# A change to a kernel

A Trainium2 kernel in raw Bass for eight cores. Each change is traced through the code before it is run; then its result is given, and at the end why.

## The inputs

From the reference program:

~~~python
kernel_name = 'mk_sandwich_d1_jaxref_4096_d950ae'
def setup_inputs(seed: int = 0):
    np.random.seed(seed)
    _w = jnp.asarray
    def _L0_attn_setup():
        import jax, jax.numpy as jnp
        import numpy as np
        NUM_HEADS = 32
        NUM_KV_HEADS = 8
        HEAD_DIM = 128
        HIDDEN = 4096
        B, L = (2, 4096)
        def _phi(x):
            return jax.nn.elu(x) + 1.0
        key = jax.random.key(seed)
        ks = jax.random.split(key, 9)
        s = 1.0 / np.sqrt(HIDDEN)
        return {'hidden_states': jax.random.normal(ks[0], (B, L, HIDDEN), jnp.float32), 'Wq': jax.random.normal(ks[1], (HIDDEN, HIDDEN), jnp.float32) * s, 'bq': jnp.zeros((HIDDEN,), jnp.float32), 'Wk': jax.random.normal(ks[2], (NUM_KV_HEADS * HEAD_DIM, HIDDEN), jnp.float32) * s, 'bk': jnp.zeros((NUM_KV_HEADS * HEAD_DIM,), jnp.float32), 'Wv': jax.random.normal(ks[3], (NUM_KV_HEADS * HEAD_DIM, HIDDEN), jnp.float32) * s, 'bv': jnp.zeros((NUM_KV_HEADS * HEAD_DIM,), jnp.float32), 'Wo': jax.random.normal(ks[4], (HIDDEN, HIDDEN), jnp.float32) * s, 'bo': jnp.zeros((HIDDEN,), jnp.float32)}
    _L0_attn_in = _L0_attn_setup()
    def _L0_ffn_setup():
        import jax, jax.numpy as jnp
        import numpy as np
        _TRIPLES = [(1, 2, 3), (1, 4, 5), (1, 7, 6), (2, 4, 6), (2, 5, 7), (3, 4, 7), (3, 6, 5)]
        def _oct_struct():
            S = np.zeros((8, 8, 8), np.float32)
            S[0, 0, 0] = 1.0
            for i in range(1, 8):
                S[0, i, i] = 1.0
                S[i, 0, i] = 1.0
                S[i, i, 0] = -1.0
            for a, b, c in _TRIPLES:
                for x, y, z in ((a, b, c), (b, c, a), (c, a, b)):
                    S[x, y, z] = 1.0
                    S[y, x, z] = -1.0
            return jnp.asarray(S)
        S_OCT = _oct_struct()
        N_EMBD = 4096
        HIDDEN = 10928
        def ternary_dequant(W):
            scale = jnp.mean(jnp.abs(W))
            Wq = scale * jnp.clip(jnp.round(W / scale), -1.0, 1.0)
            return W + jax.lax.stop_gradient(Wq - W)
        def oct_ternary_linear(xp, W):
            Wq = ternary_dequant(W)
            M = jnp.einsum('jik,jod->koid', S_OCT, Wq)
            return jnp.einsum('...id,koid->...ko', xp, M)
        key = jax.random.key(seed)
        k1, k2, k3, k4 = jax.random.split(key, 4)
        B, T = (2, 2048)
        d8, h8 = (N_EMBD // 8, HIDDEN // 8)
        std_in = 1.0 / np.sqrt(N_EMBD)
        std_h = 1.0 / np.sqrt(HIDDEN)
        return {'x': jax.random.normal(k1, (B, T, N_EMBD), jnp.float32), 'w_gate': jax.random.normal(k2, (8, h8, d8), jnp.float32) * std_in, 'w_up': jax.random.normal(k3, (8, h8, d8), jnp.float32) * std_in, 'w_down': jax.random.normal(k4, (8, d8, h8), jnp.float32) * std_h}
    _L0_ffn_in = _L0_ffn_setup()
    _d = {
        "L0_attn_hidden_states": _L0_attn_in["hidden_states"],
        "L0_attn_Wq": _L0_attn_in["Wq"],
        "L0_attn_bq": _L0_attn_in["bq"],
        "L0_attn_Wk": _L0_attn_in["Wk"],
        "L0_attn_bk": _L0_attn_in["bk"],
        "L0_attn_Wv": _L0_attn_in["Wv"],
        "L0_attn_bv": _L0_attn_in["bv"],
        "L0_attn_Wo": _L0_attn_in["Wo"],
        "L0_attn_bo": _L0_attn_in["bo"],
        "L0_ffn_w_gate": _L0_ffn_in["w_gate"],
        "L0_ffn_w_up": _L0_ffn_in["w_up"],
        "L0_ffn_w_down": _L0_ffn_in["w_down"],
    }
    _x0 = _d["L0_attn_hidden_states"]
    _d["L0_attn_hidden_states"] = jax.random.normal(jax.random.fold_in(jax.random.key(seed), 1), (4, 2048, 4096), dtype=_x0.dtype)
    del _x0
    return _d
~~~

## The kernel

This version passes the check below. Parts that the changes do not touch are left out, as marked.

~~~python
import contextlib
import numpy as np
import concourse.bass as bass
import concourse.mybir as mybir
from concourse.bass_utils import run_bass_kernel_spmd
F32 = mybir.dt.float32
I32 = mybir.dt.int32
BF16 = mybir.dt.bfloat16
AF = mybir.ActivationFunctionType
ALU = mybir.AluOpType
AX = mybir.AxisListType
SEQ, OWN, D, DKV = (2048, 1024, 4096, 1024)
H8, D8 = (1366, 512)
NOC = 11
# ... lines 15 to 22 left out
NU = 768
def _oct_singles():
    TR = [(1, 2, 3), (1, 4, 5), (1, 7, 6), (2, 4, 6), (2, 5, 7), (3, 4, 7), (3, 6, 5)]
    S = np.zeros((8, 8, 8), int)
    S[0, 0, 0] = 1
    for i in range(1, 8):
        S[0, i, i] = 1
        S[i, 0, i] = 1
        S[i, i, 0] = -1
    for a, b, c in TR:
        for x, y, z in ((a, b, c), (b, c, a), (c, a, b)):
            S[x, y, z] = 1
            S[y, x, z] = -1
    out = [[] for _ in range(8)]
    for k in range(8):
        sk = -1 if k == 0 else 1
        for j in range(8):
            for i in range(8):
                if S[j, i, k] != 0 and S[j, i, k] * sk < 0:
                    out[k].append((i, j))
    return out
SINGLES = _oct_singles()
assert [len(s) for s in SINGLES] == [1, 3, 3, 3, 3, 3, 3, 3]
def _kv_steps():
    out = []
    nw = 0
    for g in range(4):
# ... lines 50 to 67 stand in the diff
                nw += 1
        assert len(kinds) <= len(secs)
        out += [(s, k[0], k[1], k[2]) for s, k in zip(secs, kinds)]
    assert nw == 132
    return out
KVSTEP = _kv_steps()
KV_AT = {s[0]: b for b, s in enumerate(KVSTEP)}
STAT_SEC = {g: max(s[0] for s in KVSTEP if s[1] == 'S' and s[2] == g) + 1 for g in (1, 2, 3)}
STAT_AT = {v: g for g, v in STAT_SEC.items()}
def _prep_secs():
    ok = [u for u in range(262, 640) if not (u > 390 and u <= 513 and u % 16 in (0, 1, 15))]
    return [ok[i * len(ok) // 132] for i in range(132)]
PSEC = _prep_secs()
# ... lines 81 to 87 stand in the diff
    gu = {}
    for n in range(4 * LN_SLOTS):
# ... lines 90 to 95 stand in the diff
    seq = []
    for r in range(8):
        seq.append(('H', r, r))
        seq += plain[2 * r:2 * r + 2]
    seq.append((0, 0, 0))
    seq += plain[16:]
    assert len(seq) == 30
# ... lines 103 to 105 left out
DH = []
for _k, _i, _j in DSEQ:
    _w = _j if _k == 'H' else 8 + _j
    _h = _i if _k == 'H' else 8 + _i
    if _w not in DW:
# ... lines 111 to 116 stand in the diff
    return p[1] if p[0] == 'H' else 8 + p[1]
DW_LAST = {w: max(n for n, p in enumerate(DSEQ) if _w_of(p) == w) for w in DW}
DH_LAST = {h: max(n for n, p in enumerate(DSEQ) if _h_of(p) == h) for h in DH}
DK_FIRST = {k: min(n for n, p in enumerate(DSEQ) if p[0] == k) for k in range(8)}
DK_LAST = {k: max(n for n, p in enumerate(DSEQ) if p[0] == k) for k in range(8)}
DH_POS = {r: DSEQ.index(('H', r, r)) for r in range(8)}
def build_program():
# ... lines 124 to 144 left out
    wt_d = dint('wt', [2, NOC, 128, 4, 16, 128], BF16)
    dwt_d = dint('dwt', [16, 128, NOC, 512], BF16)
    hb_d = dint('hb', [8, 16, 128, NOC, 256], BF16)
    def sb(name, shape, dt, kb):
        return nc.alloc_sbuf_tensor_at(name, shape, dt, offset=SB0 + int(kb * KB))
# ... lines 150 to 152 left out
    ST = sb('ST', [128, 16, 1024], F32, 64)
    RAW = sb('RAW', [128, 4, 1024], F32, 128)
    WH = sb('WH', [128, 5, 1024], BF16, 144)
    WL = sb('WL', [128, 5, 1024], BF16, 154)
    BG = sb('BG', [128, 3, 1024], F32, 164)
# ... lines 158 to 164 stand in the diff
    VTH = sb('VTH', [128, 2, 4, 129], BF16, 198)
    VTL = sb('VTL', [128, 2, 4, 129], BF16, 200.0625)
    PR = sb('PR', [128, 2, 1024], F32, 164)
    PX = sb('PX', [128, 2, 16, 128], BF16, 172)
# ... lines 169 to 184 left out
    WT = sb('WT', [128, 2, 4, 16, 128], BF16, 112)
# ... lines 186 to 200 left out
    SM = sb('SM', [128, 160], F32, 205.625)
    bq_c = SM[:, 0:32]
    bq1_c = SM[:, 32:64]
    MVs = SM[:, 64:72].rearrange('p (t c) -> p t c', c=2)
# ... lines 205 to 212 left out
    SCP = SM[:, 108:111]
    SCN = SM[:, 112:115]
    NMR = SM[:, 116:117]
    C2 = SM[:, 117:118]
# ... lines 217 to 223 stand in the diff
    cst_in = sem('cst_in')
    x_in = [sem(f'x_in{i}') for i in range(16)]
    XT0, HP0 = 32, 96
    raw_in = [sem(f'raw_in{i}') for i in range(4)]
# ... lines 228 to 239 left out
    wt_in = [sem(f'wt_in{i}') for i in range(2)]
# ... lines 241 to 246 left out
    w_hi, w_lo, w_mm, blk_mm = sem('w_hi'), sem('w_lo'), sem('w_mm'), sem('blk_mm')
    bn, aggr, rsq, dg, mr_mm, mr_cp = sem('bn'), sem('aggr'), sem('rsq'), sem('dg'), sem('mr_mm'), sem('mr_cp')
    c_sub, c_mul, c_hi, c_lo = sem('c_sub'), sem('c_mul'), sem('c_hi'), sem('c_lo')
    absum, abtot, th_mm, thc = sem('absum'), sem('abtot'), sem('th_mm'), sem('thc')
    z_add, k_min, k_exp, k_phi, k_hi, k_lo, v_hi, v_lo = (sem('z_add'), sem('k_min'), sem('k_exp'), sem('k_phi'),
                                                         sem('k_hi'), sem('k_lo'), sem('v_hi'), sem('v_lo'))
# ... lines 253 to 260 left out
    fill_mm, had_ev, wht, pl_add, silu, hmul = sem('fill_mm'), sem('had_ev'), sem('wht'), sem('pl_add'), sem('silu'), sem('hmul')
# ... lines 262 to 271 left out
    def bg_done(b):
        _, kind, g, i = KVSTEP[b]
        if kind == 'S':
            return bn, 32 * g + 2 * i + 2
        if kind == 'W':
# ... lines 277 to 290 left out
    def sp_raw(e, u):
        if u >= 4:
            e.wait_ge(w_lo, u - 3)
        e.dma_start(out=RAW[:, u % 4], in_=wsrc(u)).then_inc(raw_in[u % 4], 16)
    def sp_bg(e, b):
        sec, kind, g, i = KVSTEP[b]
# ... lines 297 to 299 left out
        if kind == 'S':
            row = (1024, 1536, 512, 0)[g] + (i // 4) * 128
            src = x_d[row:row + 128, (i % 4) * 1024:(i % 4 + 1) * 1024]
        elif kind == 'C':
# ... lines 304 to 306 left out
        e.dma_start(out=BG[:, b % 3], in_=src).then_inc(bg_in[b % 3], 16)
# ... lines 308 to 337 left out
    def sp_attn(e):
        e.dma_start(out=IDN[:], in_=id_d).then_inc(cst_in, 16)
        e.dma_start(out=bq_c, in_=bq_d).then_inc(cst_in, 16)
        for i in range(16):
            row = 1024 + (i // 4) * 128
            e.dma_start(out=ST[:, i], in_=x_d[row:row + 128, (i % 4) * 1024:(i % 4 + 1) * 1024]).then_inc(x_in[i], 16)
        for u in range(4):
            sp_raw(e, u)
        for j in range(16):
            e.wait_ge(bn, 2 * j + 2)
            e.dma_start(out=ST[:, j], in_=xf_d[0, j]).then_inc(x_in[j], 16)
        for u in range(4, 7):
            sp_raw(e, u)
        for u in range(NU):
            if u + 7 < NU:
                sp_raw(e, u + 7)
            if u < 256 and u % 16 == 3:
                blk = u // 16
                if blk >= 1:
                    e.wait_ge(z_add, 4 * blk)
                e.dma_start(out=BB[:], in_=bkv_d[blk % 4]).then_inc(bb_in, 16)
            if u + 2 in KV_AT:
                sp_bg(e, KV_AT[u + 2])
# ... lines 361 to 376 left out
            if u - 1 in PREP_AT:
                i = PREP_AT[u - 1]
                e.wait_ge(p_w, 6 * i + 6)
                if i < 88:
                    oc, lay, dcc = i // 8, (i // 4) % 2, i % 4
                    e.dma_start(out=wt_d[lay, oc, :, dcc], in_=PX[:, i % 2]).then_inc(px_out[i % 2], 16)
                else:
                    hc, q = divmod(i - 88, 4)
# ... lines 385 to 408 left out
            if u == 700:
                for i in range(2):
                    e.wait_ge(px_out[i], 16 * 66)
                e.dma_start(out=WT[:, 0], in_=wt_d[0, 0]).then_inc(wt_in[0], 16)
# ... lines 413 to 427 stand in the diff
            if n % 22 == 21 and q < 3 and 1 <= f <= 4:
                if f == 1:
                    e.wait_ge(xo_out, 16 * 8 * (q + 2))
                e.wait_ge(fill_mm, F)
                sp_xt(e, q + 1, 2 * f - 2)
# ... lines 433 to 439 stand in the diff
                lay, oc = (n + 1) % 2, ((n + 1) % 22) // 2
                e.dma_start(out=WT[:, (n + 1) % 2], in_=wt_d[lay, oc]).then_inc(wt_in[(n + 1) % 2], 16)
            if f == 6 and n >= 2 and n % 2 == 0:
                sp_h_out(e, n // 2 - 1)
            if F - 2 in LN_GU:
                tau, slot = LN_GU[F - 2]
                sp_ln(e, tau, slot, False)
                if slot >= 12 and slot % 4 == 0:
# ... lines 448 to 455 stand in the diff
        for tt in range(2):
            e.dma_start(out=hb_d[2 * q + tt].rearrange('v p o x -> p v o x')[:, :, oc, :],
                        in_=GH[:, :, tt].rearrange('p v h t -> p v (h t)')).then_inc(h_out, 16)
    def sp_dw(e, t, l):
        n = t * 16 + l
        if n >= 4:
            tp, lp = divmod(n - 4, 16)
            e.wait_ge(dn_mm, 30 * tp + DW_LAST[DW[lp]] + 1)
        e.dma_start(out=DWR[:, n % 4], in_=dwt_d[DW[l]]).then_inc(dw_in[n % 4], 16)
    def sp_dh(e, t, h):
        e.wait_ge(h_out, 32 * NOC * (t // 2 + 1))
        if h < 8:
            n = t * 8 + h
            if n >= 2:
                tp, r = divmod(n - 2, 8)
                e.wait_ge(dn_mm, 30 * tp + DH_LAST[r] + 1)
            e.dma_start(out=HR[:, n % 2], in_=hb_d[t, h].rearrange('p o (h t) -> p o h t', h=2)).then_inc(hr_in[n % 2], 16)
        else:
            i = h - 8
            if t >= 2:
                e.wait_ge(dn_mm, 30 * (t - 2) + DH_LAST[h] + 1)
            e.dma_start(out=hp(t % 2, i), in_=hb_d[t, h].rearrange('p o (h t) -> p o h t', h=2)).then_inc(x_in[t % 2 * 8 + i], 16)
    def sp_x_out(e, t):
        e.wait_ge(d_x, 4 * t + 4)
        e.dma_start(out=out_d[t * 128:t * 128 + 128, :], in_=DX[:]).then_inc(out_out, 16)
# ... lines 481 to 487 stand in the diff
                h, w = _h_of(p), _w_of(p)
                if (t, h) not in seen_h:
                    seen_h.add((t, h))
                    sp_dh(e, t, h)
                if (t, w) not in seen_w:
                    seen_w.add((t, w))
# ... lines 494 to 508 left out
    def act_hi(e, u):
        e.wait_ge(raw_in[u % 4], 16 * (u // 4 + 1))
        if u >= 5:
            e.wait_ge(w_mm, u - 4)
        e.activation(out=WH[:, u % 5], in_=RAW[:, u % 4], func=AF.Copy).then_inc(w_hi, 1)
    def act_c_hi(e, g, j, src):
        n = 16 * g + j
        e.wait_ge(c_mul, n + 1)
        if g == 1:
            e.wait_ge(c_lo, 16)
        if g >= 2:
            e.wait_ge(w_mm, 64 * (g - 1))
        if g == 3 and j == 0:
            e.wait_ge(w_mm, 128)
        e.activation(out=A[g % 2][:, 2 * j:2 * j + 2, 0, :], in_=src.rearrange('p (c t) -> p c t', c=2), func=AF.Copy).then_inc(c_hi, 1)
    def act_mr(e, g, i):
        e.wait_ge(mr_mm, 2 * g + i + 1)
        if g >= 1:
            e.wait_ge(c_lo, 16 * g)
        e.activation(out=MR[:, i], in_=PS[:, 7], func=AF.Copy).then_inc(mr_cp, 1)
    def act_kv_evict(e, blk):
        if blk % 2 == 0:
            for t in range(4):
                n = blk // 2 * 4 + t
                e.wait_ge(k_min, n + 1)
                e.activation(out=P1[:], in_=P1[:], func=AF.Exp).then_inc(k_exp, 1)
# ... lines 535 to 541 stand in the diff
    def act_v_hi(e, blk, t):
        n = blk // 2 * 4 + t
        e.wait_ge(z_add, blk * 4 + t + 1)
        if n >= 2:
# ... lines 546 to 552 stand in the diff
            src = LO if slot == 2 else LX
            e.wait_ge(ln_nm, k + 1)
            for c in range(4):
                e.activation(out=LO[:, c * 1024:c * 1024 + 1024], in_=src[:, c * 1024:c * 1024 + 1024], func=AF.Identity,
                             bias=NMR, scale=RY[:, 0:1]).then_inc(ln_ap, 1)
        if slot >= 9 and slot % 4 == 1:
            m = 4 * tau + (slot - 9) // 4
            for b in range(2):
# ... lines 561 to 563 left out
                e.activation(out=SG[:, 4 * b:4 * b + 4], in_=PS[:, b].rearrange('p (i t) -> p i t', i=4), func=AF.Copy).then_inc(ln_sg, 1)
            e.wait_ge(ln_sg, 2 * m + 2)
            e.wait_ge(xo_out, 16 * m)
            e.activation(out=XO[:, 8:16, 0, :], in_=SG[:], func=AF.Copy, scale=-16.0).then_inc(ln_ph, 1)
        if slot >= 12 and slot % 4 == 0:
            m = 4 * tau + (slot - 12) // 4
            e.wait_ge(ln_w, 6 * m + 6)
            e.activation(out=XO[:, 0:8, 0, :], in_=SG2[:], func=AF.Copy).then_inc(ln_hh, 1)
# ... lines 572 to 587 stand in the diff
                act_v_hi(e, u // 16 - 1, 2)
                act_v_hi(e, u // 16 - 1, 3)
            if u - 2 in STAT_AT:
# ... lines 591 to 599 stand in the diff
                    e.activation(out=KVH[:, 3 * b:3 * b + nh], in_=PS[:, 4 + b, 0:nh * 129].rearrange('p (h v) -> p h v', h=nh)[:, :, 0:128],
                                 func=AF.Copy).then_inc(kvt_hi, 1)
            if q_head(u, 0):
                s, m = q_head(u, 0)
# ... lines 604 to 611 left out
                e.activation(out=QH[:, n % 2], in_=QP3[:], func=AF.Copy).then_inc(q_hi, 1)
            if q_head(u, 3):
# ... lines 614 to 618 left out
                    e.wait_ge(xs_out, 256)
                    e.wait_ge(w_mm, 256)
                e.activation(out=A0[:, m, 0, :], in_=PS[:, 2 + n % 2], func=AF.Copy, scale=RC[:, m // 4:m // 4 + 1]).then_inc(at_hi, 1)
            if u in LN_AT:
# ... lines 623 to 629 stand in the diff
                    e.wait_ge(wht, 6 * (n - 1))
                    if n % 2 == 1:
                        e.wait_ge(h_hl, n // 2)
                if n == 1 and f == 0:
                    for t in range(4):
                        e.wait_ge(o_out[t], 16 * 16)
# ... lines 636 to 645 stand in the diff
                act_ln(e, *LN_GU[F])
        act_h_plain(e, 43)
        act_h_had(e, 43)
    def act_silu(e, n):
        e.wait_ge(pl_add, 4 * n + 4)
        e.activation(out=GG[:, 0:1], in_=GF[:, 0:1], func=AF.Silu, scale=SCN[:, 0:1]).then_inc(silu, 1)
        e.activation(out=GG[:, 1:8], in_=GF[:, 1:8], func=AF.Silu, scale=SCP[:, 0:1]).then_inc(silu, 1)
    def act_h_plain(e, g):
        e.wait_ge(hmul, 2 * g + 2)
        e.wait_ge(h_out, 32 * g)
        e.activation(out=GH[:, 8:16, :, 0, :], in_=GF[:].rearrange('p k (a t) -> p k a t', a=2), func=AF.Copy, scale=-16.0).then_inc(h_ph, 1)
    def act_h_had(e, g):
        e.wait_ge(h_w, 6 * g + 6)
        e.activation(out=GH[:, 0:8, :, 0, :], in_=GE[1][:].rearrange('p k (a t) -> p k a t', a=2), func=AF.Copy).then_inc(h_hh, 1)
    def act_down(e):
        for t in range(8):
            for r in range(8):
# ... lines 663 to 667 left out
                e.activation(out=DE[:, r], in_=PS[:, 0], func=AF.Copy).then_inc(d_ev, 1)
# ... lines 669 to 671 left out
    def dve_lo(e, u):
        e.wait_ge(w_hi, u + 1)
        e.tensor_tensor(out=WL[:, u % 5], in0=RAW[:, u % 4], in1=WH[:, u % 5], op=ALU.subtract).then_inc(w_lo, 1)
    def dve_rsqrt(e, s_, n, var, scale, w):
        ve, y, t = VE[:, 0:w], RY[:, 0:w], RT[:, 0:w]
        e.tensor_scalar(out=ve, in0=var, scalar1=scale, scalar2=EPS_LN, op0=ALU.mult, op1=ALU.add).then_inc(s_, 1)
        e.wait_ge(s_, n + 1)
        e.tensor_scalar(out=t.bitcast(I32), in0=ve.bitcast(I32), scalar1=1, scalar2=None, op0=ALU.arith_shift_right).then_inc(s_, 1)
        e.wait_ge(s_, n + 2)
        e.tensor_tensor(out=y.bitcast(I32), in0=MAG[:, 0:w].bitcast(I32), in1=t.bitcast(I32), op=ALU.subtract).then_inc(s_, 1)
        for i in range(3):
            k = n + 3 + 4 * i
            e.wait_ge(s_, k)
            e.tensor_tensor(out=t, in0=y, in1=y, op=ALU.mult).then_inc(s_, 1)
            e.wait_ge(s_, k + 1)
            e.tensor_tensor(out=t, in0=t, in1=ve, op=ALU.mult).then_inc(s_, 1)
            e.wait_ge(s_, k + 2)
            e.tensor_scalar(out=t, in0=t, scalar1=-0.5, scalar2=1.5, op0=ALU.mult, op1=ALU.add).then_inc(s_, 1)
            e.wait_ge(s_, k + 3)
            e.tensor_tensor(out=y, in0=y, in1=t, op=ALU.mult).then_inc(s_, 1)
    def dve_bn(e, g, i, src):
        if g >= 1:
            e.wait_ge(aggr, 4 * g)
        for h in range(2):
            e.bn_stats(out=BNS[:, i // 4, (i % 4) * 2 + h], in_=src[:, h * 512:h * 512 + 512]).then_inc(bn, 1)
    def dve_stat(e, g):
# ... lines 698 to 711 stand in the diff
        for t in range(4):
            e.tensor_scalar(out=DG[:, t * 128:t * 128 + 128], in0=IDN[:], scalar1=RY[:, t:t + 1], scalar2=None, op0=ALU.mult).then_inc(dg, 1)
    def dve_c(e, g, j, src):
        n = 16 * g + j
        s3 = src.rearrange('p (c t) -> p c t', c=2)
        e.wait_ge(mr_cp, 2 * g + 2)
        for c in range(2):
            e.tensor_tensor(out=s3[:, c], in0=s3[:, c], in1=MR[:, 0], op=ALU.subtract).then_inc(c_sub, 1)
# ... lines 720 to 722 left out
    def dve_c_lo(e, g, j, src):
        n = 16 * g + j
        e.wait_ge(c_hi, n + 1)
        e.tensor_tensor(out=A[g % 2][:, 2 * j:2 * j + 2, 1, :], in0=src.rearrange('p (c t) -> p c t', c=2),
                        in1=A[g % 2][:, 2 * j:2 * j + 2, 0, :], op=ALU.subtract).then_inc(c_lo, 1)
    def dve_z(e, blk, t):
        if t < 3:
            e.wait_ge(blk_mm, 3 * blk + t + 1)
# ... lines 731 to 770 stand in the diff
            dve_v_lo(e, blk, 0)
            dve_z(e, blk, 2)
            dve_v_lo(e, blk, 1)
            dve_z(e, blk, 3)
    def dve_prep(e, i):
# ... lines 776 to 786 left out
        e.scalar_tensor_tensor(out=t8, in0=raw, scalar=TH[:, lay:lay + 1], in1=PA[:], op0=ALU.is_gt, op1=ALU.subtract).then_inc(p_t, 1)
        e.wait_ge(p_t, i + 1)
        e.tensor_tensor(out=PB[:, 0:4], in0=t8[:, 0:4], in1=t8[:, 4:8], op=ALU.add).then_inc(p_w, 1)
        e.tensor_tensor(out=PB[:, 4:8], in0=t8[:, 0:4], in1=t8[:, 4:8], op=ALU.subtract).then_inc(p_w, 1)
# ... lines 791 to 793 left out
        e.tensor_tensor(out=a4[:, :, 0], in0=b4[:, :, 0], in1=b4[:, :, 1], op=ALU.add).then_inc(p_w, 1)
        e.tensor_tensor(out=a4[:, :, 1], in0=b4[:, :, 0], in1=b4[:, :, 1], op=ALU.subtract).then_inc(p_w, 1)
# ... lines 796 to 798 left out
        e.tensor_tensor(out=x2[:, :, 0], in0=a2[:, :, 0], in1=a2[:, :, 1], op=ALU.add).then_inc(p_w, 1)
        e.tensor_tensor(out=x2[:, :, 1], in0=a2[:, :, 0], in1=a2[:, :, 1], op=ALU.subtract).then_inc(p_w, 1)
    def dve_level(e, s_, n, dst, src, lev):
# ... lines 802 to 806 left out
        e.tensor_tensor(out=dv[:, :, 0], in0=sv[:, :, 0], in1=sv[:, :, 1], op=ALU.add).then_inc(s_, 1)
        e.tensor_tensor(out=dv[:, :, 1], in0=sv[:, :, 0], in1=sv[:, :, 1], op=ALU.subtract).then_inc(s_, 1)
    def dve_ln(e, tau, slot):
        if slot in (0, 1, 5, 6):
# ... lines 811 to 823 left out
            if h:
                e.wait_ge(ln_bn, 8 * k + 8)
                e.bn_aggr(out=MVs[:, 0], in_=BNS[:, 0].rearrange('p a b -> p (a b)')).then_inc(ln_ag, 1)
# ... lines 827 to 829 left out
                dve_rsqrt(e, ln_rs, 15 * k, MVs[:, 0, 1:2], 1.0, 1)
                e.wait_ge(ln_rs, 15 * k + 15)
                e.scalar_tensor_tensor(out=NMR, in0=MVs[:, 0, 0:1], scalar=-1.0, in1=RY[:, 0:1], op0=ALU.mult, op1=ALU.mult).then_inc(ln_nm, 1)
        if slot in (3, 4):
# ... lines 834 to 836 left out
            for c in range(2 * (slot - 3), 2 * (slot - 3) + 2):
                e.tensor_tensor(out=LX[:, c * 1024:c * 1024 + 1024], in0=LX[:, c * 1024:c * 1024 + 1024], in1=LO[:, c * 1024:c * 1024 + 1024],
                                op=ALU.add).then_inc(ln_add, 1)
        if slot >= 10:
            m = 4 * tau + (slot - 10) // 4
            if slot % 4 == 2:
                e.wait_ge(ln_ph, m + 1)
                e.scalar_tensor_tensor(out=XO[:, 8:16, 1, :], in0=SG[:], scalar=-16.0, in1=XO[:, 8:16, 0, :], op0=ALU.mult,
                                       op1=ALU.subtract).then_inc(ln_pl, 1)
# ... lines 846 to 852 left out
        if slot >= 12 and slot % 4 == 0:
            m = 4 * tau + (slot - 12) // 4
            e.wait_ge(ln_hh, m + 1)
            e.tensor_tensor(out=XO[:, 0:8, 1, :], in0=SG2[:], in1=XO[:, 0:8, 0, :], op=ALU.subtract).then_inc(ln_hl, 1)
    def dve_o_evict(e, s, cb):
        n = s * 8 + cb
        for t in range(4):
# ... lines 860 to 864 left out
            e.tensor_tensor(out=OS[t][:], in0=PS[:, 4 + t], in1=BO[n % 2][:], op=ALU.add).then_inc(o_ev, 1)
    def dve_attn(e):
        for i in range(16):
            e.wait_ge(x_in[i], 16)
            dve_bn(e, 0, i, ST[:, i])
        e.wait_ge(cst_in, 32)
        e.wait_ge(ini, 5)
        dve_stat(e, 0)
# ... lines 873 to 884 stand in the diff
                dve_lo(e, u + 3)
            if u < 13:
                e.wait_ge(x_in[u + 3], 32)
                dve_c(e, 0, u + 3, ST[:, u + 3])
            if u < 14:
                dve_c_lo(e, 0, u + 2, ST[:, u + 2])
# ... lines 891 to 895 left out
            if u - 1 in KV_AT and KVSTEP[KV_AT[u - 1]][1] == 'C':
                b = KV_AT[u - 1]
                dve_c_lo(e, KVSTEP[b][2], KVSTEP[b][3], BG[:, b % 3])
# ... lines 899 to 902 left out
            if u in KV_AT:
                b = KV_AT[u]
                _, kind, g, i = KVSTEP[b]
                e.wait_ge(bg_in[b % 3], 16 * (b // 3 + 1))
                if kind == 'S':
                    dve_bn(e, g, i, BG[:, b % 3])
                elif kind == 'C':
                    dve_c(e, g, i, BG[:, b % 3])
                else:
                    lay = (g // 4) % 2 if g < 88 else 2
                    col = g // 8 * 4 + g % 4 if g < 88 else g - 88
                    e.reduce_sum(out=RED[:, lay, col:col + 1], in_=BG[:, b % 3], axis=AX.X, apply_absolute_value=True).then_inc(absum, 1)
# ... lines 915 to 917 left out
            if u == 259:
                e.wait_ge(th_mm, 1)
                for dst, k in ((TH, 0.5), (NTH, -0.5), (SCP, 0.125), (SCN, -0.125)):
                    e.tensor_scalar(out=dst, in0=PS[:, 7, 0:3], scalar1=k / NW, scalar2=None, op0=ALU.mult).then_inc(thc, 1)
            if u == 260:
                e.wait_ge(kvt_hi, 3)
                for b, nh in enumerate((3, 3, 2)):
                    kvb = PS[:, 4 + b, 0:nh * 129].rearrange('p (h v) -> p h v', h=nh)
                    e.tensor_scalar(out=RC[:, 3 * b:3 * b + nh], in0=kvb[:, :, 128], scalar1=EPS_AT, scalar2=None, op0=ALU.add).then_inc(ks_add, 1)
                e.wait_ge(ks_add, 4)
                e.reciprocal(out=RC, in_=RC).then_inc(ks_rec, 1)
                for b, nh in enumerate((3, 3, 2)):
                    kvb = PS[:, 4 + b, 0:nh * 129].rearrange('p (h v) -> p h v', h=nh)
                    e.tensor_tensor(out=KVL[:, 3 * b:3 * b + nh], in0=kvb[:, :, 0:128], in1=KVH[:, 3 * b:3 * b + nh], op=ALU.subtract).then_inc(kvt_lo, 1)
            if q_head(u, 0):
# ... lines 933 to 940 left out
                else:
                    e.wait_ge(v_lo, 32)
                e.tensor_scalar(out=QP1[:], in0=PS[:, n % 2], scalar1=bq_c[:, m:m + 1], scalar2=0.0, op0=ALU.add, op1=ALU.min).then_inc(q_min, 1)
                e.wait_ge(q_exp, n + 1)
                e.scalar_tensor_tensor(out=QP3[:], in0=PS[:, n % 2], scalar=bq1_c[:, m:m + 1], in1=QP1[:], op0=ALU.add, op1=ALU.max).then_inc(q_phi, 1)
            if q_head(u, 1):
# ... lines 947 to 949 left out
                e.tensor_tensor(out=QL[:, n % 2], in0=QP3[:], in1=QH[:, n % 2], op=ALU.subtract).then_inc(q_lo, 1)
            if q_head(u, 3):
# ... lines 952 to 954 left out
                e.scalar_tensor_tensor(out=A0[:, m, 1, :], in0=PS[:, 2 + n % 2], scalar=RC[:, m // 4:m // 4 + 1], in1=A0[:, m, 0, :],
                                       op0=ALU.mult, op1=ALU.subtract).then_inc(at_lo, 1)
            if o_blk(u):
                dve_o_evict(e, *o_blk(u))
            if u in PREP_AT:
                dve_prep(e, PREP_AT[u])
            if u in LN_AT:
                dve_ln(e, *LN_AT[u])
# ... lines 963 to 976 stand in the diff
                    e.wait_ge(h_w, 6 * g + 6)
                dve_level(e, wht, 6 * n, GF[:], GE[n % 2][:], 0)
                if n >= 2 and n % 2 == 0:
                    dve_h_lo(e, g)
# ... lines 981 to 983 left out
            if f >= 4:
                a = f - 4
                e.wait_ge(fill_mm, F + 1)
                e.tensor_tensor(out=GF[:, 2 * a:2 * a + 2], in0=GF[:, 2 * a:2 * a + 2], in1=PS[:, 2 + F % 6].rearrange('p (k t) -> p k t', k=2),
                                op=ALU.add).then_inc(pl_add, 1)
        dve_h(e, 43)
        dve_h_lo(e, 43)
    def dve_h(e, g):
# ... lines 992 to 998 left out
        e.scalar_tensor_tensor(out=GH[:, 8:16, :, 1, :].rearrange('p k a t -> p (k a) t'), in0=GF[:].rearrange('p k (a t) -> p (k a) t', a=2), scalar=-16.0,
                               in1=GH[:, 8:16, :, 0, :].rearrange('p k a t -> p (k a) t'), op0=ALU.mult, op1=ALU.subtract).then_inc(h_pl, 1)
# ... lines 1001 to 1003 left out
    def dve_h_lo(e, g):
        e.wait_ge(h_hh, g + 1)
        e.tensor_tensor(out=GH[:, 0:8, :, 1, :].rearrange('p k a t -> p (k a) t'), in0=GE[1][:].rearrange('p k (a t) -> p (k a) t', a=2),
                        in1=GH[:, 0:8, :, 0, :].rearrange('p k a t -> p (k a) t'), op=ALU.subtract).then_inc(h_hl, 1)
    def dve_down(e):
        e.tensor_tensor(out=C2, in0=SCP[:, 2:3], in1=SCP[:, 2:3], op=ALU.mult).then_inc(d_ag, 1)
        for t in range(8):
# ... lines 1011 to 1020 left out
            e.scalar_tensor_tensor(out=DF[:, 0], in0=DF[:, 0], scalar=-1.0, in1=PS[:, 0], op0=ALU.mult, op1=ALU.subtract).then_inc(d_add, 1)
            e.wait_ge(d_add, 8 * t + 1)
            e.bn_stats(out=BNS[:, 0, 0], in_=DF[:, 0]).then_inc(d_bn, 1)
            for k in range(1, 8):
                e.wait_ge(dn_mm, 30 * t + DK_LAST[k] + 1)
                e.tensor_tensor(out=DF[:, k], in0=DF[:, k], in1=PS[:, k], op=ALU.add).then_inc(d_add, 1)
# ... lines 1027 to 1029 left out
            e.bn_aggr(out=MVs[:, 0], in_=BNS[:, 0].rearrange('p a b -> p (a b)')).then_inc(d_ag, 1)
            e.wait_ge(d_ag, t + 2)
            dve_rsqrt(e, d_rs, 16 * t, MVs[:, 0, 1:2], C2, 1)
# ... lines 1033 to 1035 left out
            e.scalar_tensor_tensor(out=NMR, in0=MVs[:, 0, 0:1], scalar=-1.0, in1=RS, op0=ALU.mult, op1=ALU.mult).then_inc(d_nm, 1)
            e.wait_ge(dx_in, 16 * (t + 1))
            for c in range(4):
                e.wait_ge(d_ap, 4 * t + c + 1)
                e.tensor_tensor(out=DX[:, c * 1024:c * 1024 + 1024], in0=DX[:, c * 1024:c * 1024 + 1024],
                                in1=DF[:, 2 * c:2 * c + 2].rearrange('p k o -> p (k o)'), op=ALU.add).then_inc(d_x, 1)
    def pe_unit_tm(e, u, X, banks):
        j = u % 16
        for t in range(4):
            for cc in range(2):
# ... lines 1046 to 1049 left out
                e.matmul(out=PS[:, banks + t], lhsT=xh, rhs=wh, start=first, stop=False)
                e.matmul(out=PS[:, banks + t], lhsT=xh, rhs=wl, start=False, stop=False)
                ins = e.matmul(out=PS[:, banks + t], lhsT=xl, rhs=wh, start=False, stop=last)
            if t == 3:
                ins.then_inc(w_mm, 1)
            elif j == 15:
# ... lines 1056 to 1058 left out
    def pe_kv(e, blk, t):
        n = blk // 2 * 4 + t
        h0 = blk % 4 // 2 * 4
        e.wait_ge(v_lo, n + 1)
        e.wait_ge(k_lo, n + 1)
        for hh in range(4):
            h = h0 + hh
            bank, col = 4 + h // 3, h % 3 * 129
            kh, kl = KTH[:, t, hh * 128:hh * 128 + 128], KTL[:, t, hh * 128:hh * 128 + 128]
            first, last = n in (0, 4) and h in (0, 3, 6), n >= 28 and t == 3
            e.matmul(out=PS[:, bank, col:col + 129], lhsT=kh, rhs=VTH[:, n % 2, hh], start=first, stop=False, skip_group_check=True)
            e.matmul(out=PS[:, bank, col:col + 128], lhsT=kh, rhs=VTL[:, n % 2, hh, 0:128], start=False, stop=False, skip_group_check=True)
            ins = e.matmul(out=PS[:, bank, col:col + 129], lhsT=kl, rhs=VTH[:, n % 2, hh], start=False, stop=last, skip_group_check=True)
        ins.then_inc(kv_mm, 1)
    def pe_mr(e, g, i):
# ... lines 1074 to 1076 left out
        e.matmul(out=PS[:, 7], lhsT=ONE[:], rhs=DG[:], start=True, stop=True).then_inc(mr_mm, 1)
    def pe_q(e, u):
        s = 0 if u < 512 else 1
        m, j = divmod(u - UQ[s], 4)
# ... lines 1081 to 1083 left out
        for cc in range(8):
            c = 8 * j + cc
            wh, wl = WH[:, u % 5, cc * 128:cc * 128 + 128], WL[:, u % 5, cc * 128:cc * 128 + 128]
            e.matmul(out=PS[:, n % 2], lhsT=wh, rhs=A1[:, c, 0, :], start=j == 0 and cc == 0, stop=False)
            e.matmul(out=PS[:, n % 2], lhsT=wh, rhs=A1[:, c, 1, :], start=False, stop=False)
            ins = e.matmul(out=PS[:, n % 2], lhsT=wl, rhs=A1[:, c, 0, :], start=False, stop=j == 3 and cc == 7)
        ins.then_inc(w_mm, 1)
    def pe_at(e, s, m):
# ... lines 1092 to 1098 left out
        e.matmul(out=PS[:, 2 + n % 2], lhsT=KVH[:, h], rhs=QH[:, n % 2], start=True, stop=False)
        e.matmul(out=PS[:, 2 + n % 2], lhsT=KVH[:, h], rhs=QL[:, n % 2], start=False, stop=False)
        e.matmul(out=PS[:, 2 + n % 2], lhsT=KVL[:, h], rhs=QH[:, n % 2], start=False, stop=True).then_inc(at_mm, 1)
    def pe_ln(e, tau, slot):
        if slot >= 8 and slot % 4 == 0 and slot < 24:
# ... lines 1104 to 1106 left out
            for b in range(2):
                if m >= 1:
                    e.wait_ge(ln_sg, 2 * m - 1 + b)
                for i in range(4):
                    c = (4 * b + i) * 512 + d * 128
                    ins = e.transpose(out=PS[:, b, i * 128:i * 128 + 128], in_=LO[:, c:c + 128], identity=IDN[:])
                ins.then_inc(ln_tr, 1)
    def pe_attn(e):
# ... lines 1115 to 1118 left out
        for u in range(NU):
            e.wait_ge(w_lo, u + 1)
            if u < 256:
# ... lines 1122 to 1124 left out
                if u % 16 == 0 and blk >= 1:
                    e.wait_ge(z_add, 4 * blk - 3)
                for t in pe_unit_tm(e, u, A[g % 2], 0):
                    if blk >= 1:
                        e.wait_ge(z_add, 4 * blk - 3 + t)
            elif u in range(UQ[0], UO[0]) or u in range(UQ[1], UO[1]):
                if u == 256:
                    e.wait_ge(z_add, 64)
# ... lines 1133 to 1135 left out
            else:
                s = 0 if u < 512 else 1
                cb, j = divmod(u - UO[s], 16)
# ... lines 1139 to 1158 left out
            if u == 257:
                e.wait_ge(abtot, 1)
                e.wait_ge(mr_cp, 8)
                e.matmul(out=PS[:, 7, 0:3], lhsT=ONE[:], rhs=R3, start=True, stop=True).then_inc(th_mm, 1)
            if q_head(u, 1):
                pe_at(e, *q_head(u, 1))
            if u in LN_AT:
# ... lines 1166 to 1172 stand in the diff
                e.wait_ge(wt_in[n % 2], 16 * (n // 2 + 1))
            if F == 0:
                e.wait_ge(at_lo, 64)
# ... lines 1176 to 1184 stand in the diff
                for half in range(2):
                    r = 2 * f + half
                    if n % 22 == 0:
                        e.wait_ge(x_in[r], XT0 + 16 * (q + 1))
                    for dcc in range(4):
                        w = WT[:, n % 2, dcc, r]
                        for hl in range(2):
                            ins = e.matmul(out=PS[:, bank, half * 256:half * 256 + 256].rearrange('p (a t) -> p a t', a=2), lhsT=w,
                                           rhs=XT[:, r, :, dcc, hl, :], start=dcc == 0 and hl == 0, stop=dcc == 3 and hl == 1)
            else:
                for half in range(2):
                    items = SINGLES[2 * (f - 4) + half]
                    for m, (i, j) in enumerate(items):
                        if n % 22 == 0:
                            e.wait_ge(x_in[8 + i], XT0 + 16 * (q + 1))
                        for dcc in range(4):
                            w = WT[:, n % 2, dcc, 8 + j]
                            for hl in range(2):
                                ins = e.matmul(out=PS[:, bank, half * 256:half * 256 + 256].rearrange('p (a t) -> p a t', a=2), lhsT=w,
                                               rhs=XT[:, 8 + i, :, dcc, hl, :], start=m == 0 and dcc == 0 and hl == 0,
                                               stop=m == len(items) - 1 and dcc == 3 and hl == 1)
            ins.then_inc(fill_mm, 1)
            if F in LN_GU:
                pe_ln(e, *LN_GU[F])
    def pe_down(e):
        for t in range(8):
            for n, p in enumerate(DSEQ):
# ... lines 1212 to 1215 left out
                if k == 'H':
# ... lines 1217 to 1222 left out
                    elif t >= 1:
# ... lines 1224 to 1226 left out
                else:
# ... lines 1228 to 1230 left out
                    if n == DK_FIRST[k]:
                        if k == 0:
                            e.wait_ge(d_ev, 8 * t + 8)
                        elif t >= 1:
                            e.wait_ge(d_add, 8 * (t - 1) + k + 1)
                        else:
                            e.wait_ge(pl_add, 4 * 88)
                            e.wait_ge(had_ev, 4 * 88)
                first = k == 'H' or n == DK_FIRST[k]
                last = k == 'H' or n == DK_LAST[k]
                for hc in range(NOC):
                    for hl in range(2):
                        ins = e.matmul(out=PS[:, bank], lhsT=lhs[:, hc, hl], rhs=DWR[:, l % 4, hc], start=first and hc == 0 and hl == 0,
                                       stop=last and hc == NOC - 1 and hl == 1)
                ins.then_inc(dn_mm, 1)
    with nc.Block() as blk:
# ... lines 1247 to 1262 left out
        def b_pool(e):
            e.memset(ONE[:], 1.0).then_inc(ini, 1)
            e.memset(MAG.bitcast(I32), 1597463007).then_inc(ini, 1)
            e.memset(VTH[:, :, :, 128:129], 1.0).then_inc(ini, 1)
            e.memset(RED[:], 0.0).then_inc(ini, 1)
            e.memset(VTL[:, :, :, 128:129], 0.0).then_inc(ini, 1)
# ... lines 1269 to 1275 left out
def kernel(**inputs):
# ... lines 1277 to 1296 left out
    for core in range(N_CORES):
# ... lines 1298 to 1304 left out
        in_maps.append(m)
    nc = build_program()
    res = run_bass_kernel_spmd(nc, in_maps, core_ids=list(range(N_CORES)))
    y = np.empty((4, SEQ, D), np.float32)
    for core in range(N_CORES):
# ... lines 1310 to 1312 left out
~~~

## The check

Each version is built for the chip and then run in the instruction-level simulator with its race detector on. The run must end, and the outputs must be finite and agree with the reference within bounds. A version can fail by a data race, a semaphore race, a deadlock, NaN or inf, wrong values, a read of memory that it has not written, or a refusal by the build. The simulator fills memory that was never written with NaN and refuses most reads of bytes that still belong to an earlier tile.

## Change 1, to the kernel above

~~~diff
--- before.py
+++ after.py
@@ -50,18 +50,22 @@
         secs = [g * 64 + l for l in range(13 if g == 0 else 1, 64) if l % 16 != 0]
         kinds = []
         if g < 3:
-            kinds += [('S', g + 1, i) for i in range(16)]
-            rest = secs[16:]
-            nc_ = 0
-            for n in range(len(rest)):
-                left = len(rest) - n
-                if n >= 6 and nc_ < 16 and (n % 2 == 0 or left <= 16 - nc_):
+            ns_, nc_, wait = 0, 0, 0
+            for n, sec in enumerate(secs):
+                if sec % 16 == 15 or sec < 17:
+                    kinds.append(('W', nw, 0))
+                    nw += 1
+                elif ns_ < 16:
+                    kinds.append(('S', g + 1, ns_))
+                    ns_ += 1
+                elif wait >= 6 and nc_ < 16 and (n % 2 == 0 or len(secs) - n <= 16 - nc_ + 2):
                     kinds.append(('C', g + 1, nc_))
                     nc_ += 1
                 else:
                     kinds.append(('W', nw, 0))
                     nw += 1
-            assert nc_ == 16
+                    wait += ns_ == 16
+            assert nc_ == 16 and (secs[0] + 22) % 16 < 10
         else:
             while nw < 132:
                 kinds.append(('W', nw, 0))
@@ -81,7 +85,7 @@
 PREP_AT = {u: i for i, u in enumerate(PSEC)}
 LN_SLOTS = 25
 def _ln_secs():
-    ok = [u for u in range(646, 768) if u % 16 not in (0, 1)]
+    ok = [u for u in range(644, 768) if u % 16 not in (0, 1, 15)]
     at = {}
     for n in range(4 * LN_SLOTS):
         at[ok[n]] = (n // LN_SLOTS, n % LN_SLOTS)
@@ -90,6 +94,26 @@
         gu[12 + 3 * n] = (4 + n // LN_SLOTS, n % LN_SLOTS)
     return at, gu
 LN_AT, LN_GU = _ln_secs()
+def _fills():
+    out = []
+    for n in range(88):
+        if n == 0:
+            for f in range(4):
+                out += [(n, f), (n + 1, f)]
+            out += [(n, f) for f in range(4, 8)]
+        elif n == 1:
+            out += [(n, f) for f in range(4, 8)]
+        else:
+            out += [(n, f) for f in range(8)]
+    return out
+FILLS = _fills()
+HAD_NO = {nf: h + 1 for h, nf in enumerate([nf for nf in FILLS if nf[1] < 4])}
+XT_PLAIN = []
+for _k in range(8):
+    for _i, _j in SINGLES[_k]:
+        if 8 + _i not in XT_PLAIN:
+            XT_PLAIN.append(8 + _i)
+assert len(XT_PLAIN) == 8
 def _down_order():
     plain = [(k, i, j) for j in range(1, 8) for k in range(1, 8) for (i, jj) in SINGLES[k] if jj == j]
     assert len(plain) == 21
@@ -111,6 +135,7 @@
         DW.append(_w)
     if _h not in DH:
         DH.append(_h)
+HP_NO = {h - 8: n for n, h in enumerate([h for h in DH if h >= 8])}
 def _w_of(p):
     return p[2] if p[0] == 'H' else 8 + p[2]
 def _h_of(p):
@@ -158,7 +183,7 @@
     MR = sb('MR', [128, 2, 512], F32, 176)
     DG = sb('DG', [128, 512], F32, 180)
     BB = sb('BB', [128, 512], F32, 182)
-    Z = sb('Z', [128, 2, 512], F32, 184)
+    Z = (sb('Z0', [128, 512], F32, 184), sb('Z1', [128, 512], F32, 186), DG)
     P1 = sb('P1', [128, 512], F32, 188)
     KTH = sb('KTH', [128, 4, 512], BF16, 190)
     KTL = sb('KTL', [128, 4, 512], BF16, 194)
@@ -217,7 +242,7 @@
     RS = SM[:, 118:119]
     PS = es.enter_context(nc.psum_tensor('PS', [128, 8, 512], F32))
     def hp(par, i):
-        n = par * 8 + i
+        n = par * 8 + HP_NO[i]
         return HP[:, n] if n < 11 else HP2[:, n - 11]
     def sem(name):
         return es.enter_context(nc.semaphore(name))
@@ -413,15 +438,15 @@
     def sp_xt(e, q, v):
         e.dma_start(out=XT[:, v], in_=xt_d[q, v]).then_inc(x_in[v], 16)
     def sp_gate_up(e):
+        e.wait_ge(w_lo, NU)
+        e.dma_start(out=WT[:, 1], in_=wt_d[1, 0]).then_inc(wt_in[1], 16)
         e.wait_ge(xo_out, 16 * 8)
         e.wait_ge(w_mm, NU)
-        for v in range(16):
+        for v in list(range(8)) + XT_PLAIN:
             sp_xt(e, 0, v)
-        e.wait_ge(w_lo, NU)
-        e.dma_start(out=WT[:, 1], in_=wt_d[1, 0]).then_inc(wt_in[1], 16)
         sp_o_out(e, 1, 7)
         for F in range(88 * 8):
-            n, f = divmod(F, 8)
+            n, f = FILLS[F]
             q = n // 22
             if F == 2:
                 sp_ln(e, 4, 0, True)
@@ -433,7 +458,7 @@
                 sp_xt(e, q + 1, 2 * f - 1)
             if n % 22 == 0 and n > 0 and f == 0:
                 e.wait_ge(fill_mm, F)
-                for v in range(8, 16):
+                for v in XT_PLAIN:
                     sp_xt(e, q, v)
             if f == 0 and 1 <= n < 87:
                 e.wait_ge(fill_mm, 8 * n)
@@ -448,8 +473,12 @@
                     sp_ln_out(e, tau, (slot - 12) // 4)
             if n == 87 and f in (1, 2, 3, 4):
                 sp_dw(e, 0, f - 1)
-            if n == 87 and f in (5, 6):
-                sp_dh(e, 0, f - 5)
+            if n == 87 and f == 5:
+                sp_dh(e, 0, 0)
+                sp_dh(e, 0, 1)
+                for h in [h for h in DH if h >= 8][:5]:
+                    e.wait_ge(fill_mm, F - 1)
+                    sp_dh(e, 0, h)
     def sp_h_out(e, g):
         q, oc = divmod(g, NOC)
         e.wait_ge(h_hl, g + 1)
@@ -481,7 +510,7 @@
     def sp_down(e):
         e.wait_ge(fill_mm, 88 * 8)
         dw_n, dh_n = 4, 0
-        seen_h = {(0, 0), (0, 1)}
+        seen_h = {(0, 0), (0, 1)} | {(0, h) for h in [h for h in DH if h >= 8][:5]}
         seen_w = {(0, w) for w in DW[:4]}
         for t in range(8):
             for n, p in enumerate(DSEQ):
@@ -535,7 +564,7 @@
                 e.wait_ge(k_phi, n + 1)
                 if blk >= 2:
                     e.wait_ge(kv_mm, blk // 2 * 4)
-                e.activation(out=KTH[:, t], in_=Z[:, t % 2], func=AF.Copy).then_inc(k_hi, 1)
+                e.activation(out=KTH[:, t], in_=Z[(4 * blk + t) % 3][:], func=AF.Copy).then_inc(k_hi, 1)
         else:
             act_v_hi(e, blk, 0)
             act_v_hi(e, blk, 1)
@@ -546,7 +575,7 @@
             e.wait_ge(kv_mm, n - 1)
         else:
             e.wait_ge(ini, 5)
-        e.activation(out=VTH[:, n % 2, :, 0:128], in_=Z[:, t % 2].rearrange('p (h v) -> p h v', h=4), func=AF.Copy).then_inc(v_hi, 1)
+        e.activation(out=VTH[:, n % 2, :, 0:128], in_=Z[(4 * blk + t) % 3][:].rearrange('p (h v) -> p h v', h=4), func=AF.Copy).then_inc(v_hi, 1)
     def act_ln(e, tau, slot):
         if slot in (2, 7):
             k = 2 * tau + (slot == 7)
@@ -572,16 +601,19 @@
     def act_attn(e):
         act_hi(e, 0)
         act_mr(e, 0, 0)
+        act_hi(e, 1)
         act_mr(e, 0, 1)
-        for j in range(3):
+        act_hi(e, 2)
+        for j in range(2):
             act_c_hi(e, 0, j, ST[:, j])
-        act_hi(e, 1)
-        act_hi(e, 2)
         for u in range(NU):
             if u + 3 < NU:
                 act_hi(e, u + 3)
-            if u < 13:
-                act_c_hi(e, 0, u + 3, ST[:, u + 3])
+            if u < 14:
+                act_c_hi(e, 0, u + 2, ST[:, u + 2])
+            if u - 1 in KV_AT and KVSTEP[KV_AT[u - 1]][1] == 'C':
+                b = KV_AT[u - 1]
+                act_c_hi(e, KVSTEP[b][2], KVSTEP[b][3], BG[:, b % 3])
             if u % 16 == 0 and 16 <= u <= 256:
                 act_kv_evict(e, u // 16 - 1)
             if u % 16 == 2 and 18 <= u <= 258 and (u // 16 - 1) % 2 == 1:
@@ -591,9 +623,6 @@
                 act_mr(e, STAT_AT[u - 2], 0)
             if u - 4 in STAT_AT:
                 act_mr(e, STAT_AT[u - 4], 1)
-            if u in KV_AT and KVSTEP[KV_AT[u]][1] == 'C':
-                b = KV_AT[u]
-                act_c_hi(e, KVSTEP[b][2], KVSTEP[b][3], BG[:, b % 3])
             if u == 260:
                 e.wait_ge(kv_mm, 32)
                 for b, nh in enumerate((3, 3, 2)):
@@ -623,7 +652,7 @@
                 act_ln(e, *LN_AT[u])
     def act_gate_up(e):
         for F in range(88 * 8):
-            n, f = divmod(F, 8)
+            n, f = FILLS[F]
             if f < 4:
                 e.wait_ge(fill_mm, F + 1)
                 if n >= 2 and f == 0:
@@ -636,10 +665,12 @@
                 e.activation(out=GE[n % 2][:, 2 * f:2 * f + 2], in_=PS[:, 2 + F % 6].rearrange('p (k t) -> p k t', k=2),
                              func=AF.Copy).then_inc(had_ev, 1)
             if f == 1 and n >= 1:
-                if n % 2 == 1:
+                if n % 2 == 0:
+                    act_h_plain(e, n // 2 - 1)
+                elif n > 1:
                     act_silu(e, n - 1)
-                else:
-                    act_h_plain(e, n // 2 - 1)
+            if f == 4 and n == 1:
+                act_silu(e, 0)
             if f == 4 and n >= 2 and n % 2 == 0:
                 act_h_had(e, n // 2 - 1)
             if F in LN_GU:
@@ -698,14 +729,17 @@
         e.wait_ge(bn, 32 * g + 32)
         if g >= 1:
             e.wait_ge(dg, 8 * g)
+            e.wait_ge(rsq, 15 * g)
         for t in range(4):
             e.bn_aggr(out=MVs[:, t], in_=BNS[:, t].rearrange('p a b -> p (a b)')).then_inc(aggr, 1)
         e.wait_ge(aggr, 4 * g + 4)
-        dve_rsqrt(e, rsq, 15 * g, MVs[:, :, 1], 1.0, 4)
         if g >= 1:
             e.wait_ge(mr_mm, 2 * g)
+            nb = STAT_SEC[g] // 16
+            e.wait_ge(k_lo if nb % 2 else v_lo, 4 * ((nb + 1) // 2))
         for t in range(4):
             e.tensor_scalar(out=DG[:, t * 128:t * 128 + 128], in0=IDN[:], scalar1=MVs[:, t, 0:1], scalar2=None, op0=ALU.mult).then_inc(dg, 1)
+        dve_rsqrt(e, rsq, 15 * g, MVs[:, :, 1], 1.0, 4)
     def dve_dg_r(e, g):
         e.wait_ge(rsq, 15 * g + 15)
         e.wait_ge(mr_mm, 2 * g + 1)
@@ -731,40 +765,46 @@
         else:
             e.wait_ge(w_mm, 16 * (blk + 1))
         e.wait_ge(bb_in, 16 * (blk + 1))
-        if t < 2:
+        n = 4 * blk + t
+        if t < 3:
             if blk >= 1:
                 e.wait_ge(k_lo if blk % 2 else v_lo, 4 * ((blk + 1) // 2))
         else:
-            e.wait_ge(v_lo if blk % 2 else k_lo, blk // 2 * 4 + t - 1)
-        e.tensor_tensor(out=Z[:, t % 2], in0=PS[:, t], in1=BB[:], op=ALU.add).then_inc(z_add, 1)
+            e.wait_ge(v_lo if blk % 2 else k_lo, blk // 2 * 4 + 1)
+        if n % 3 == 2:
+            e.wait_ge(mr_mm, 2 + 2 * sum(16 * (blk + 1) > STAT_SEC[g] for g in (1, 2, 3)))
+        e.tensor_tensor(out=Z[n % 3][:], in0=PS[:, t], in1=BB[:], op=ALU.add).then_inc(z_add, 1)
     def dve_k_min(e, blk, t):
         e.wait_ge(z_add, 4 * blk + t + 1)
         if blk // 2 * 4 + t >= 1:
             e.wait_ge(k_phi, blk // 2 * 4 + t)
-        e.tensor_scalar(out=P1[:], in0=Z[:, t % 2], scalar1=0.0, scalar2=None, op0=ALU.min).then_inc(k_min, 1)
+        e.tensor_scalar(out=P1[:], in0=Z[(4 * blk + t) % 3][:], scalar1=0.0, scalar2=None, op0=ALU.min).then_inc(k_min, 1)
     def dve_k_phi(e, blk, t):
         e.wait_ge(k_exp, blk // 2 * 4 + t + 1)
-        e.scalar_tensor_tensor(out=Z[:, t % 2], in0=Z[:, t % 2], scalar=1.0, in1=P1[:], op0=ALU.add, op1=ALU.max).then_inc(k_phi, 1)
+        e.scalar_tensor_tensor(out=Z[(4 * blk + t) % 3][:], in0=Z[(4 * blk + t) % 3][:], scalar=1.0, in1=P1[:], op0=ALU.add, op1=ALU.max).then_inc(k_phi, 1)
     def dve_k_lo(e, blk, t):
         e.wait_ge(k_hi, blk // 2 * 4 + t + 1)
-        e.tensor_tensor(out=KTL[:, t], in0=Z[:, t % 2], in1=KTH[:, t], op=ALU.subtract).then_inc(k_lo, 1)
+        e.tensor_tensor(out=KTL[:, t], in0=Z[(4 * blk + t) % 3][:], in1=KTH[:, t], op=ALU.subtract).then_inc(k_lo, 1)
     def dve_v_lo(e, blk, t):
         n = blk // 2 * 4 + t
         e.wait_ge(v_hi, n + 1)
-        e.tensor_tensor(out=VTL[:, n % 2, :, 0:128], in0=Z[:, t % 2].rearrange('p (h v) -> p h v', h=4), in1=VTH[:, n % 2, :, 0:128],
+        e.tensor_tensor(out=VTL[:, n % 2, :, 0:128], in0=Z[(4 * blk + t) % 3][:].rearrange('p (h v) -> p h v', h=4), in1=VTH[:, n % 2, :, 0:128],
                         op=ALU.subtract).then_inc(v_lo, 1)
     def dve_kv_evict(e, blk):
         if blk % 2 == 0:
             dve_z(e, blk, 0)
             dve_k_min(e, blk, 0)
             dve_z(e, blk, 1)
-            for t in range(4):
+            dve_k_phi(e, blk, 0)
+            dve_k_min(e, blk, 1)
+            dve_z(e, blk, 2)
+            dve_k_lo(e, blk, 0)
+            dve_z(e, blk, 3)
+            for t in range(1, 4):
                 dve_k_phi(e, blk, t)
                 if t < 3:
                     dve_k_min(e, blk, t + 1)
                 dve_k_lo(e, blk, t)
-                if t < 2:
-                    dve_z(e, blk, t + 2)
         else:
             dve_z(e, blk, 0)
             dve_z(e, blk, 1)
@@ -873,12 +913,12 @@
         e.tensor_scalar(out=bq1_c, in0=bq_c, scalar1=1.0, scalar2=None, op0=ALU.add).then_inc(ks_add, 1)
         dve_lo(e, 0)
         dve_dg_r(e, 0)
+        dve_lo(e, 1)
         for j in range(3):
             e.wait_ge(x_in[j], 32)
             dve_c(e, 0, j, ST[:, j])
             if j >= 1:
                 dve_c_lo(e, 0, j - 1, ST[:, j - 1])
-        dve_lo(e, 1)
         dve_lo(e, 2)
         for u in range(NU):
             if u + 3 < NU:
@@ -963,14 +1003,14 @@
     def dve_gate_up(e):
         dve_o_evict(e, 1, 7)
         for F in range(88 * 8):
-            n, f = divmod(F, 8)
+            n, f = FILLS[F]
             g = n // 2 - 1
             if f == 0 and n >= 2 and n % 2 == 0:
                 dve_h(e, g)
             if F in LN_GU:
                 dve_ln(e, *LN_GU[F])
             if f == 4:
-                e.wait_ge(had_ev, 4 * n + 4)
+                e.wait_ge(had_ev, HAD_NO[(n, 3)])
                 if n % 2 == 1:
                     e.wait_ge(silu, n + 1)
                 elif n >= 2:
@@ -1166,7 +1206,7 @@
                 pe_ln(e, *LN_AT[u])
     def pe_gate_up(e):
         for F in range(88 * 8):
-            n, f = divmod(F, 8)
+            n, f = FILLS[F]
             q = n // 22
             bank = 2 + F % 6
             if f == 0:
@@ -1176,9 +1216,9 @@
             if F in (2, 3, 4, 5):
                 e.wait_ge(o_ev, 59 + F)
             if F >= 6:
-                pn, pf = divmod(F - 6, 8)
+                pn, pf = FILLS[F - 6]
                 if pf < 4:
-                    e.wait_ge(had_ev, 4 * pn + pf + 1)
+                    e.wait_ge(had_ev, HAD_NO[(pn, pf)])
                 else:
                     e.wait_ge(pl_add, 4 * pn + pf - 3)
             if f < 4:
~~~

### Trace

**Step 1. The hunks, in order.**
- `_kv_steps`: new S/C/W order, so `KVSTEP`, `KV_AT` and `STAT_SEC` move.
- `_ln_secs`: LN sections start at 644 and skip u%16==15.
- New `FILLS`, `HAD_NO`, `XT_PLAIN`; new `HP_NO`.
- `Z` becomes three [128,512] buffers, the third being `DG`. `hp` is renumbered.
- `sp_gate_up`: the `WT[:, 1]` load comes first, XT loads are reordered, and the loop follows `FILLS`. Five plain hb tiles are loaded at n==87, and `seen_h` is extended.
- ACT: Z indices, prologue order, `act_c_hi` at u-1, `act_silu(0)` moved, and the loop over `FILLS`.
- DVE: `dve_stat` order and waits, `dve_z`, the K evict order, prologue, `had_ev` count.
- PE: `FILLS`, and bank-reuse waits through `HAD_NO`.

**Step 2. Does `_kv_steps` still satisfy its asserts?**
For g=0, `secs` has 3+15+15+15 = 48 entries. 13, 14, 15 are W, 17..30 give 14 S, 31 is W, and 33, 34 end S. Then 35..40 are six W (`wait`=6). C falls on 41, 43, 45, then 49 to 61 without a gap: 3+13 = 16. W is 16.
For g=1, S ends at 82 and C runs from 90 to 124, 16 in all, leaving 28 W. g=2 is the same, shifted by 64. W totals 72, and the 60 sections of g=3 make 132. Offsets (13+22)%16=3 and (65+22)%16=7 are below 10. The asserts hold.

**Step 3. Does `Z[2]` = `DG` collide with statistics?**
`STAT_SEC` is 35, 83, 147. At 35, nb=2 and `v_lo` must reach 4, which is block 1's last subtraction. At 83, nb=5 and `k_lo` must reach 12 (K blocks 0, 2, 4). At 147, nb=9 and it must reach 20. Each `k_lo`/`v_lo` follows `k_hi`/`v_hi`, so ACT's reads are covered as well.
In the other direction, `dve_z` with n%3==2 waits `mr_mm` ≥ 2 plus 2 per finished stat: 4 for block 2, whose evict waits `w_mm` 48. ACT takes the two MR copies at 37 and 39, well before 48. PE's own call sites are left out.

**Step 4. Is the Z rotation safe inside a block?**
t=0,1,2 take three distinct buffers and wait for the whole previous block. t=3 reuses t=0's and waits `blk // 2 * 4 + 1` of this block's `k_lo` or `v_lo`. In the K evict, `dve_k_lo(e, blk, 0)` stands before `dve_z(e, blk, 3)`; in the V evict, `dve_v_lo(e, blk, 0)` does. No instruction waits for a later one on its own queue. `P1` is held by `k_phi` before the next min.

**Step 5. `dve_stat`.**
`MVs` is rewritten after `rsq` reaches 15*g (3+12 increments a call), so the late rsqrt has read it. DG copies follow `aggr` 4g+4. `RY` is rewritten after `dg` 8*g. Ordered.

**Step 6. Prologue and the moved `act_c_hi`.**
DVE's prologue needs `c_hi` 1 and 2; ACT's prologue issues both. At u=0 DVE's `dve_c_lo` of 2 needs `c_hi` 3, and ACT issues j=2 at u=0 from `c_mul` already produced. The last is j=15 at u=13 on both. For BG, DVE's `c_lo` at u waits ACT's `c_hi` at the same u, which waits `c_mul` from u-1. Forced W at u%16==15 keeps C conversions away from an evict. No cycle.

**Step 7. LN sections.**
From 644, 11 sections and then 7×13 give 102, enough for 100. The second Q pass ends at unit 639, so its stage at lag 3 would be 643. The aliases of LX and LO are in left-out lines, so nothing is concluded there.

**Step 8. The early `WT[:, 1]` load.**
`WT` starts at 112 KB and each half is 4·16·128·2 = 16 KB, so half 1 is 128..144 KB, exactly `RAW`. `e.wait_ge(w_lo, NU)` precedes it, and each `w_lo` followed `w_hi`, so both readers are finished.

**Step 9. `FILLS` on PE, ACT and DVE.**
F0..F7 are (0,0),(1,0),(0,1),(1,1),(0,2),(1,2),(0,3),(1,3). F8..F11 are (0,4..7), F12..F15 are (1,4..7), and F16 is (2,0).
`HAD_NO[(0,3)]`=7 and `HAD_NO[(1,3)]`=8 match ACT's increments. Bank 2+F%6 waits on FILLS[F-6]; for F=14 that is (0,4), giving `pl_add` ≥ 1. `act_silu(0)` at F12 waits `pl_add` 4, and DVE then waits `silu` 2. These counts are right.

**Step 10. `FILLS` on the weight prefetch. Does `fill_mm` ≥ 8n still mean that tile n-1 is finished?**
The SP lines are `if f == 0 and 1 <= n < 87:`, `e.wait_ge(fill_mm, 8 * n)`, then `e.dma_start(out=WT[:, (n + 1) % 2], ...)`. With `n, f = FILLS[F]`, n=1, f=0 now occurs at F=1. SP waits `fill_mm` ≥ 8 and loads tile 2 into `WT[:, 0]`.
Eight completed fills are F0..F7: four of tile 0 and four of tile 1. Tile 0's plain half, F8..F11, still runs `w = WT[:, n % 2, dcc, 8 + j]` with n=0, reading `WT[:, 0]` at indices 8..15. The DMA writes all 16 indices of that half. Tile 0 finishes only at `fill_mm` = 12.

**Step 11. Does anything else order them?**
PE's F8 waits bank reuse through `had_ev` and XT arrival through `x_in[8 + i]`; neither follows or precedes the new DMA. `wt_in[0]` at 32 is awaited by PE only at (2,0), F16. SP has no other printed wait between the `fill_mm` 8 check and the load. The Trainium skill's DMA page says software's ordering is by semaphore, and none links F8..F11's reads to this write. The write and reads are unordered.
For n=2, F=16 waits 16, and tile 1 is done by then; later n keep the old order. Only n=1 is broken.

**Step 12. Remaining places.**
At F=701 the hb loads wait `fill_mm` 700, so (87,0..3) are complete. Five hp tiles of 5632 bytes make 28160, below the 32768 bytes of XT 0..7; the base of HP is left out. `seen_h` matches the tiles loaded.

**Step 13. Weighing.**
The interleave of tiles 0 and 1 was not carried into the prefetch count: `WT[:, 0]` is overwritten after eight fills while four fills still read it. The accesses are unordered on every schedule. The attention-phase changes closed in the printed lines, so the forecast is that the race detector reports a data race on WT between SP's DMA and PE's matmuls. Wrong values would be only its consequence.

Verdict before the run: it fails with a data race (chance of passing: 4 in 100).

### Result

The version failed with a data race.

~~~text
RaceCondition: Single-core race (core 0)
WRITE(WT_82) without proper synchronization with prior op READ(WT_82) which is PE instruction #19275, but this WRITE is only synchronized with PE instructions through #19273. The current op is SDMA packets on HWDGE queue of SP (qSPDynamicHW) engines 0,1,2,3,4,5,6,7,8,9,10,11,12,13,14,15 (#1468 on engine 0).
Prior Instruction I-40347 :  PE Matmult out=[dt.float32@PS_set+2048:[[4096, 128], [1, 256]]] in=[dt.bfloat16@XT_81_set+16512:[[32768, 128], [1024, 2], [1, 128]], dt.bfloat16@WT_82_set+1024:[[16384, 128], [1, 128]]] start_tensor_calc=False stop_tensor_calc=False tile_size=(128, 128) tile_position=(0, 0) 
Current Instruction I-2988 :  SP DMACopy out=[dt.bfloat16@WT_82_set:[[16384, 128], [1, 8192]]] in=[dt.bfloat16@wt_set+1048576:[[8192, 128], [1, 8192]]] queue=qSPDynamicHW mode=Copy oob_is_err=True cce_op=AluOpType.bypass single_packet=False ant_dge_precooked=True  update:S[wt_in0]+=16
~~~

## Trying a fix

Steps 10 and 11 found it. The WRITE is SP's load of tile 2 (`wt_set+1048576`, lay 0, oc 1) into `WT[:, 0]`. The READ, PE #19275, is in fill (0, 4): `WT_82_set+1024` is index 8, `PS_set+2048` bank 4. A repair must await tile 0's last fill, count 12.

~~~diff
--- before.py
+++ after.py
@@ -462,5 +462,5 @@
                     sp_xt(e, q, v)
             if f == 0 and 1 <= n < 87:
-                e.wait_ge(fill_mm, 8 * n)
+                e.wait_ge(fill_mm, FILLS.index((n - 1, 7)) + 1)
                 lay, oc = (n + 1) % 2, ((n + 1) % 22) // 2
                 e.dma_start(out=WT[:, (n + 1) % 2], in_=wt_d[lay, oc]).then_inc(wt_in[(n + 1) % 2], 16)
~~~

The count becomes 12 for n=1 and stays 8n from n=2, so every prefetch follows the last reader of its half. SP now stands at F=1 until twelve fills end, holding back `sp_ln(e, 4, 0, True)`; its first consumer is at F=12, and the first twelve fills need no later SP command, so no cycle appears. The remaining risk is a second fault behind this one, in the early hb loads or their left-out waits in `pe_down`. Chance of passing: 83 in 100.

The patched version passed the check.

The run confirms that count 12 closes the race in the simulator, with no second fault; the patched version was not run on a chip. The patch cures the fault and keeps the interleave. It gives up one overlap: with the check left at F=1, `sp_ln(e, 4, 0, True)`, at F=2, cannot be issued before twelve fills end. The other printed fill counts need no mending.

## Why change 1 failed

The deciding rule comes from the code: `fill_mm` counts fills in `FILLS` order, so a threshold means a finished tile only at that tile's last place in the list. In the original kernel `divmod(F, 8)` made `8 * n` equal tile n-1's end, and this alone kept the load behind the reads. A chip could be harmed as well: the Trainium skill's page "Trainium Architecture — The Big Picture" calls unsynced concurrent access to the same memory a real hazard, so the fills could read tile 2's weights (not run).

The trace in hindsight. The forecast of the trace was right, for the right cause, in steps 10 and 11. Step 6's "keeps C conversions away from an evict" holds only for an evict's start at u%16==0: the C of section 97 is converted at u=98, where ACT also issues `act_v_hi` for t=2 and 3 of block 5; the conversion waits for `c_mul` from u=97 and for `w_mm` 64, which earlier units give, so there is still no cycle. Step 7's "unit 639" and lag 643 rest on left-out `UQ`/`UO` values. Steps 3, 6 and 12 leave PE call sites, `c_mul` lines and the HP base unseen. The patched version leaves all of those places unchanged, so in the simulator they settle as sound.

To carry over. When the order of work items is changed, recheck each semaphore threshold computed from the old numbering, here `8 * n`, against the last reader's place in the new sequence.
